# A change to a kernel

A Trainium2 kernel in Tile. Each change is traced through the code before it is run; then its result is given, and at the end why.

## The inputs

From the reference program:

~~~python
kernel_name = 'mk_seq_preln_d1_jaxref_r4_c6da50'
_drawn_inputs = setup_inputs
def setup_inputs(seed: int=0):
    np.random.seed(seed)
    _w = jnp.asarray
    def _L0_attn_setup():
        import jax, jax.numpy as jnp
        import numpy as np
        B, T, D = (4, 1024, 256)
        HD = 64
        H = D // HD
        C = 64
        key = jax.random.key(seed)
        k1, k2, k3 = jax.random.split(key, 3)
        out = jax.random.normal(k1, (B, T, D), jnp.float32)
        W_write = jax.random.normal(k2, (D, D), jnp.float32) * 0.03
        W_read = jax.random.normal(k3, (D, D), jnp.float32) * 0.03
        decay = jnp.full((H,), 4.6, jnp.float32)
        log_alpha = jnp.log(jnp.full((H,), 0.03, jnp.float32))
        return {'out': out, 'W_write': W_write, 'W_read': W_read, 'decay': decay, 'log_alpha': log_alpha}
    _L0_attn_in = _L0_attn_setup()
    def _L0_ffn_setup():
        import jax, jax.numpy as jnp
        import numpy as np
        NUM_EXPERTS = 8
        TOP_K = 2
        key = jax.random.key(seed)
        ks = jax.random.split(key, 6)
        B, S, D, F = (2, 512, 256, 1024)
        E = NUM_EXPERTS
        sd = 1.0 / np.sqrt(D)
        sf = 1.0 / np.sqrt(F)
        return {'x': jax.random.normal(ks[0], (B, S, D), dtype=jnp.float32), 'gate_w': jax.random.normal(ks[1], (E, D), dtype=jnp.float32) * sd, 'w1': jax.random.uniform(ks[2], (F, E, D), dtype=jnp.float32, minval=-sd, maxval=sd), 'b1': jax.random.uniform(ks[3], (E, F), dtype=jnp.float32, minval=-sd, maxval=sd), 'w2': jax.random.uniform(ks[4], (D, E, F), dtype=jnp.float32, minval=-sf, maxval=sf), 'b2': jax.random.uniform(ks[5], (E, D), dtype=jnp.float32, minval=-sf, maxval=sf)}
    _L0_ffn_in = _L0_ffn_setup()
    _d = {'L0_attn_out': _L0_attn_in['out'], 'L0_attn_W_write': _L0_attn_in['W_write'], 'L0_attn_W_read': _L0_attn_in['W_read'], 'L0_attn_decay': _L0_attn_in['decay'], 'L0_attn_log_alpha': _L0_attn_in['log_alpha'], 'L0_ffn_gate_w': _L0_ffn_in['gate_w'], 'L0_ffn_w1': _L0_ffn_in['w1'], 'L0_ffn_b1': _L0_ffn_in['b1'], 'L0_ffn_w2': _L0_ffn_in['w2'], 'L0_ffn_b2': _L0_ffn_in['b2']}
    _x0 = _d['L0_attn_out']
    _d['L0_attn_out'] = jax.random.normal(jax.random.fold_in(jax.random.key(seed), 1), (2, 2048, 256), dtype=_x0.dtype)
    del _x0
    return _d
def setup_inputs(seed=0):
    import zlib
    import numpy as np
    out = dict(_drawn_inputs(seed))
    spreads = {'L0_attn_decay': (4.599999904632568, 0.2), 'L0_attn_log_alpha': (-3.5065579414367676, 0.2)}
    factors = {'L0_ffn_b1': 8.0, 'L0_ffn_b2': 8.0}
    for name, (base, spread) in spreads.items():
        noise = np.random.default_rng([zlib.crc32(name.encode()), seed]).standard_normal(out[name].shape)
        drawn = base * np.exp(spread * noise) if base else spread * noise
        out[name] = jnp.asarray(drawn.astype(out[name].dtype))
    for name, factor in factors.items():
        out[name] = (out[name] * factor).astype(out[name].dtype)
    return out
~~~

## The kernel

This version passes the check below.

~~~python
from contextlib import ExitStack
import concourse.bass as bass
import concourse.tile as tile
from concourse import mybir
from concourse.ap import dram_disjoint_views
from concourse.bass import IndirectOffsetOnAxis, ds
from concourse.masks import make_identity
from concourse._compat import with_exitstack
F32 = mybir.dt.float32
I32 = mybir.dt.int32
AF = mybir.ActivationFunctionType
ALU = mybir.AluOpType
AX = mybir.AxisListType
PSUM = bass.MemoryType.PSUM
ENG = mybir.EngineType
P = 128
B, T, D = 2, 2048, 256
H, HD = 4, 64
E, F = 8, 1024
N = B * T
NC = T // P
G = 4
NG = N // (G * P)
FC = F // P
SB = 128
RB = N + SB
ROW = D + E + 1
DUMMY = E * RB
EPS = 1e-5
def full_by(q):
    return max(0, -(-(2 * G * P * (q + 1) - E * (SB - 1)) // SB))
EARLY = [0] + [full_by(q) - (full_by(q - 1) if q > 1 else 0) for q in range(1, NG - 1)]
NMAX = (2 * N + E * (SB - 1)) // SB - sum(EARLY)
NTILE = sum(EARLY) + NMAX
@with_exitstack
def block_kernel(
    ctx: ExitStack,
    tc: tile.TileContext,
    x: bass.AP,
    wwT: bass.AP,
    wrT: bass.AP,
    wr: bass.AP,
    decay: bass.AP,
    log_alpha: bass.AP,
    gateT: bass.AP,
    w1: bass.AP,
    b1: bass.AP,
    w2: bass.AP,
    b2: bass.AP,
    out: bass.AP,
    slots: bass.AP,
):
    nc = tc.nc
    keep = ctx.enter_context(tc.tile_pool(name="keep", bufs=1))
    grp = ctx.enter_context(tc.tile_pool(name="grp", bufs=2))
    chk = ctx.enter_context(tc.tile_pool(name="chk", bufs=2))
    sml = ctx.enter_context(tc.tile_pool(name="sml", bufs=2))
    tok = ctx.enter_context(tc.tile_pool(name="tok", bufs=3))
    ps_t = ctx.enter_context(tc.tile_pool(name="ps_t", bufs=1, space=PSUM))
    ps_m = ctx.enter_context(tc.tile_pool(name="ps_m", bufs=3, space=PSUM))
    ps_s = ctx.enter_context(tc.tile_pool(name="ps_s", bufs=1, space=PSUM))
    ps_y = ctx.enter_context(tc.tile_pool(name="ps_y", bufs=2, space=PSUM))
    def one(shape, dt, name):
        return keep.tile(shape, dt, name=name)
    w2_sb = one([P, E, FC * D], F32, "w2_sb")
    b1_sb = one([P, E, FC], F32, "b1_sb")
    def load_x(p):
        xin = chk.tile([P, B, D], F32, tag="xin", name=f"xin_{p}", bufs=3)
        nc.sync.dma_start(xin, x.rearrange("b t d -> t b d")[p * P : (p + 1) * P])
        return xin
    ctx.enter_context(tc.manual_schedule(engines={ENG.PE, ENG.DVE, ENG.Activation, ENG.Pool, ENG.SP}))
    wwg = one([P, 2, D + E], F32, "wwg")
    wrg = one([P, 2, D + E], F32, "wrg")
    dec = one([P, 6], F32, "dec")
    lal = one([P, 2], F32, "lal")
    wr_sb = one([P, 2, D], F32, "wr_sb")
    xins = {0: load_x(0)}
    nc.scalar.dma_start(dec, decay)
    nc.scalar.dma_start(lal, log_alpha)
    nc.sync.dma_start(wwg[:, :, :D], wwT.rearrange("(c p) o -> p c o", p=P))
    nc.scalar.dma_start(wwg[:, :, D:], gateT.rearrange("(c p) e -> p c e", p=P))
    xins[1] = load_x(1)
    nc.scalar.dma_start(wrg[:, :, :D], wrT.rearrange("(c p) o -> p c o", p=P))
    nc.scalar.dma_start(wr_sb, wr.rearrange("(c p) o -> p c o", p=P))
    def iota(t, pattern, base, step):
        nc.gpsimd.iota(t, pattern, base=base, channel_multiplier=step, allow_small_or_imprecise_dtypes=True)
        return t
    ident = one([P, P], F32, "ident")
    make_identity(nc, ident)
    expo = one([P, G], F32, "expo")
    nc.gpsimd.memset(expo, -0.5)
    age = iota(one([P, P], F32, "age"), [[1, P]], -1, -1)
    pos = iota(one([P, P], F32, "pos"), [[1, P]], 0, 0)
    left = iota(one([P, 1], F32, "left"), [[0, 1]], P - 1, -1)
    neg = one([P, 6], F32, "neg")
    nc.vector.tensor_scalar(neg, dec, -1.0, None, ALU.mult)
    mag = one([P, 6], F32, "mag")
    nc.vector.tensor_tensor(mag, dec, neg, ALU.max)
    lg = one([P, 6], F32, "lg")
    nc.scalar.activation(lg, mag, AF.Exp, scale=-1.0)
    alpha = one([P, 2], F32, "alpha")
    nc.scalar.activation(alpha, lal, AF.Exp)
    nc.vector.tensor_scalar(neg, neg, 0.0, None, ALU.max)
    nc.vector.tensor_scalar(age, age, 0.0, None, ALU.max)
    def decays():
        nc.vector.tensor_scalar(lg, lg, 1.0, None, ALU.add)
        nc.scalar.activation(lg, lg, AF.Ln)
        yield
        nc.vector.tensor_tensor(lg, lg, neg, ALU.add)
        nc.vector.tensor_scalar(lg, lg, -1.0, None, ALU.mult)
        nc.vector.tensor_scalar(g_w, lg[:, 0:H], left, None, ALU.mult)
        for h in range(H):
            nc.scalar.activation(dmask[:, h % 2, h // 2, :], age, AF.Exp, scale=lg[:, h : h + 1])
        dmask4 = dmask.rearrange("p j g c -> p (j g) c")
        nc.gpsimd.affine_select(
            out=dmask4, in_=dmask4, pattern=[[0, H], [1, P]], compare_op=ALU.is_gt,
            fill=0.0, base=0, channel_multiplier=-1,
        )
        nc.scalar.activation(g_w, g_w, AF.Exp)
        nc.scalar.activation(g_c, lg[:, 4:6], AF.Exp, scale=float(P))
        for hh in range(2):
            nc.scalar.activation(g_p[:, hh, :], pos, AF.Exp, scale=lg[:, 4 + hh : 5 + hh])
        yield
    dmask = one([P, 2, 2, P], F32, "dmask")
    g_p = one([P, 2, P], F32, "g_p")
    g_w = one([P, H], F32, "g_w")
    g_c = one([P, 2], F32, "g_c")
    ones = one([P, P], F32, "ones")
    before = one([P, P], F32, "before")
    state = one([P, B, 2, HD], F32, "state")
    pcol = one([P, 1], F32, "pcol")
    empty = one([P, ROW], F32, "empty")
    ebase, e_of, rank_e = one([P, E], F32, "ebase"), one([P, E], F32, "e_of"), one([P, E], F32, "rank_e")
    carry, taken = one([P, E], F32, "carry"), one([P, E], F32, "taken")
    jj = one([P, NMAX], F32, "jj")
    token = one([P, NC, B], F32, "token")
    not_over = one([P, E, E], F32, "not_over")
    base_e = one([P, G, E], F32, "base_e")
    def setup_rest():
        nc.gpsimd.memset(ones, 1.0)
        nc.gpsimd.memset(state, 0.0)
        iota(pcol, [[0, 1]], 0, 1)
        nc.gpsimd.memset(empty, 0.0)
        nc.gpsimd.tensor_scalar(empty[:, ROW - 1 : ROW], pcol, float(N), None, ALU.add)
        nc.scalar.dma_start(slots[DUMMY : DUMMY + SB, :], empty)
        nc.scalar.dma_start(out[N : N + SB, :], empty[:, :D])
        nc.gpsimd.memset(before, 1.0)
        nc.gpsimd.affine_select(
            out=before, in_=before, pattern=[[1, P]], compare_op=ALU.is_gt,
            fill=0.0, base=0, channel_multiplier=-1,
        )
        iota(ebase, [[RB, E]], 0, 0)
        iota(e_of, [[1, E]], 0, 0)
        iota(rank_e, [[-1, E]], E, 0)
        nc.gpsimd.tensor_copy(carry, ebase)
        nc.gpsimd.tensor_copy(taken, ebase)
        iota(jj, [[1, NMAX]], 0, 0)
        iota(token, [[P, NC], [T, B]], 0, 1)
        nc.gpsimd.memset(not_over, 1.0)
        nc.gpsimd.affine_select(
            out=not_over, in_=not_over, pattern=[[1, E], [-1, E]], compare_op=ALU.is_ge,
            fill=0.0, base=0, channel_multiplier=0,
        )
        nc.gpsimd.memset(base_e, 2.718281828459045)
        nc.scalar.dma_start(b1_sb, b1)
    slot_views = iter(dram_disjoint_views(slots, 2 * N // P + E + NTILE))
    out_views = iter(dram_disjoint_views(out, NC + NTILE))
    def behind(ins, names):
        for name in names:
            tc.add_manual_dep(
                ins.ins, name, mybir.DependencyInfo(mybir.DependencyClass.Sync, mybir.DependencyReason.DATA),
                reason="rows in DRAM",
            )
    def up_to(q, writes):
        mine = [name for group, name in writes if group <= q]
        writes[:] = [w for w in writes if w[0] > q]
        return mine
    def wide(t, k):
        return t.unsqueeze(2).to_broadcast([P, t.shape[1], k])
    def by_e(t, n):
        return t.unsqueeze(1).to_broadcast([P, n, t.shape[1]])
    def rstd_of(var, n, name):
        ve = sml.tile([P, n], F32, tag=f"ve{n}", name=f"ve_{name}")
        nc.vector.tensor_scalar(ve, var, EPS, None, ALU.add)
        r = sml.tile([P, n], F32, tag=f"rstd{n}", name=f"rstd_{name}")
        nc.gpsimd.tensor_tensor(r, ve, expo[:, :n], ALU.pow)
        return ve, r
    def shift_of(mean, r, n, name):
        nm = sml.tile([P, n], F32, tag=f"shift{n}", name=f"shift_{name}")
        nc.vector.scalar_tensor_tensor(nm, mean, -1.0, r, ALU.mult, ALU.mult)
        return nm
    gsum = one([P, E], F32, "gsum")
    ys, wks, yTs, x1s, ups, stats2, rgs, wkgs = {}, {}, {}, {}, {}, {}, {}, {}
    shifts, decayed, vs, rdTs, means = {}, {}, {}, {}, {}
    EASY = 8
    BUSY = 8
    LATE = 6
    mark = {}
    landing = []
    def group_tiles(q):
        if q not in x1s:
            x1s[q] = grp.tile([P, G, D + E], F32, tag="x1", name=f"x1_{q}")
            stats2[q] = grp.tile([P, G, 2], F32, tag="mv2", name=f"mv2_{q}")
            means[q] = grp.tile([P, G], F32, tag="mean1", name=f"mean1_{q}")
        return x1s[q], stats2[q]
    def norm_stats(p):
        xin = xins[p]
        st = sml.tile([P, B, 6], F32, tag="st", name=f"st_{p}")
        mv = sml.tile([P, B, 2], F32, tag="mv", name=f"mv_{p}", bufs=3)
        for b in range(B):
            nc.vector.bn_stats(st[:, b, :], xin[:, b, :])
            nc.vector.bn_aggr(mv[:, b, :], st[:, b, :])
        ups[p] = (mv, *rstd_of(mv[:, :, 1], B, f"a{p}"))
    def norm(p):
        xin = xins[p]
        mv, ve, rstd = ups[p]
        shift = shift_of(mv[:, :, 0], rstd, B, f"a{p}")
        ups[p] = (mv, ve, rstd, shift)
        up = sml.tile([P, B], F32, tag="up", name=f"up_{p}")
        nc.vector.tensor_scalar(up, rstd, 1.0, None, ALU.add)
        shifts[p] = (shift, up)
        if p < EASY:
            normed(p)
    def normed(p):
        xin, (mv, ve, rstd, shift) = xins[p], ups[p]
        ups[p] = (mv, ve, rstd)
        y = chk.tile([P, B, D], F32, tag="y", name=f"y_{p}", bufs=3)
        for b in range(B):
            if 0 < p < EASY:
                nc.scalar.activation(
                    y[:, b, :], xin[:, b, :], AF.Identity, bias=shift[:, b : b + 1], scale=rstd[:, b : b + 1]
                )
            else:
                nc.vector.tensor_scalar(
                    y[:, b, :], xin[:, b, :], rstd[:, b : b + 1], shift[:, b : b + 1], ALU.mult, ALU.add
                )
        wk = chk.tile([P, B, D], F32, tag="wk", name=f"wk_{p}")
        if p == 0:
            nc.gpsimd.memset(wk[0:1, :, :], 0.0)
        else:
            nc.sync.dma_start(wk[0:1, :, :], ys[p - 1][127:128, :, :])
        nc.sync.dma_start(wk[1:113, :, :], y[0:112, :, :])
        nc.sync.dma_start(wk[113:128, :, :], y[112:127, :, :])
        ys[p], wks[p] = y, wk
        if p + 2 < NC:
            xins[p + 2] = load_x(p + 2)
    def sums(p):
        q, at = p // 2, 2 * (p % 2)
        xin, (shift, up) = xins.pop(p), shifts.pop(p)
        x1, _ = group_tiles(q)
        for b in range(B):
            nc.scalar.activation(
                x1[:, at + b, :D], xin[:, b, :], AF.Identity, bias=shift[:, b : b + 1], scale=up[:, b : b + 1]
            )
    def gate_parts(p):
        mv, ve, rstd = ups[p]
        at = 2 * (p % 2)
        nc.gpsimd.tensor_copy(means[p // 2][:, at : at + B], mv[:, :, 0])
        std1 = sml.tile([P, B], F32, tag="std1", name=f"std1_{p}", bufs=3)
        nc.vector.tensor_tensor(std1, ve, rstd, ALU.mult)
        nc.vector.tensor_scalar(std1, std1, 1.0, None, ALU.add)
        ups[p] = std1
    def transposes(p):
        yT = chk.tile([P, B, 2, P + 1], F32, tag="yT", name=f"yT_{p}")
        pt = ps_t.tile([P, B, 2, P], F32, tag="pt", name=f"pt_{p}")
        for b in range(B):
            for c in range(2):
                nc.tensor.transpose(pt[:, b, c, :], ys[p][:, b, c * P : (c + 1) * P], ident)
        if p == 0:
            nc.gpsimd.memset(yT[:, :, :, 0:1], 0.0)
            nc.vector.tensor_copy(yT[:, :, :, 1:], pt)
        else:
            nc.scalar.copy(yT[:, :, :, 0:1], yTs[p - 1][:, :, :, P : P + 1])
            nc.scalar.copy(yT[:, :, :, 1:], pt)
        yTs[p] = yT
    def scaled_reads(p):
        if p:
            rg = chk.tile([P, B, 2, P], F32, tag="rg", name=f"rg_{p}", bufs=1)
            nc.vector.tensor_tensor(
                rg, yTs[p][:, :, :, 1:], g_p.unsqueeze(1).to_broadcast([P, B, 2, P]), ALU.mult
            )
            rgs[p] = rg
    def scaled_writes(p):
        if p < NC - 1:
            wkg = chk.tile([P, B, H, HD], F32, tag="wkg", name=f"wkg_{p}", bufs=1)
            wk = wks[p].rearrange("p b (h d) -> p b h d", h=H)
            if p < EASY:
                for h in range(H):
                    nc.scalar.activation(wkg[:, :, h], wk[:, :, h], AF.Identity, scale=g_w[:, h : h + 1])
            else:
                for b in range(B):
                    nc.vector.tensor_tensor(
                        wkg[:, b], wk[:, b], g_w.unsqueeze(2).to_broadcast([P, H, HD]), ALU.mult
                    )
            wkgs[p] = wkg
    def second_stats(p):
        q, at = p // 2, 2 * (p % 2)
        x1, mv2 = group_tiles(q)
        st2 = sml.tile([P, B, 6], F32, tag="st2", name=f"st2_{p}")
        for b in range(B):
            nc.vector.bn_stats(st2[:, b, :], x1[:, at + b, :D])
            nc.vector.bn_aggr(mv2[:, at + b, :], st2[:, b, :])
    def decay_state(p):
        decayed[p] = chk.tile([P, B, 2, HD], F32, tag="decayed", name="decayed", bufs=1)
        if p < EASY:
            for hh in range(2):
                nc.scalar.activation(decayed[p][:, :, hh], state[:, :, hh], AF.Identity, scale=g_c[:, hh : hh + 1])
            return
        nc.gpsimd.tensor_tensor(
            decayed[p], state, g_c.unsqueeze(1).unsqueeze(3).to_broadcast([P, B, 2, HD]), ALU.mult
        )
    def result(p):
        q, at = p // 2, 2 * (p % 2)
        x1, _ = group_tiles(q)
        for b in range(B):
            pool, tag = (ps_y, "py") if p + 1 < BUSY else (ps_m, "pm")
            pO = pool.tile([P, D + E], F32, tag=tag, name=f"pO_{p}_{b}")
            for c in range(2):
                nc.tensor.matmul(
                    pO, lhsT=rdTs[p][:, c, b * P : (b + 1) * P], rhs=wrg[:, c, :], start=(c == 0), stop=(c == 1)
                )
            nc.vector.tensor_tensor(x1[:, at + b, :], x1[:, at + b, :], pO, ALU.add)
            if b == B - 1:
                rows = next(out_views)[:N].rearrange("(b t) d -> t b d", b=B)
                row_write = nc.sync.dma_start(rows[p * P : (p + 1) * P], x1[:, at : at + B, :D])
                landing.append((q, row_write.ins.name))
                second_stats(p)
            yield
    def attention(p):
        q, at = p // 2, 2 * (p % 2)
        first, last = p == 0, p == NC - 1
        x1, _ = group_tiles(q)
        yT = yTs[p]
        if not last:
            norm(p + 1)
        for b in range(B):
            pv = ps_m.tile([P, D + E], F32, tag="pm", name=f"pv_{p}_{b}")
            for c in range(2):
                nc.tensor.matmul(pv, lhsT=yT[:, b, c, 1:], rhs=wwg[:, c, :], start=(c == 0), stop=(c == 1))
            v = chk.tile([P, D + E], F32, tag="v", name=f"v_{p}_{b}")
            mark[0] = nc.scalar.copy(v, pv).ins.name
            vs[b] = v
        pS = ps_s.tile([P, 2, 512], F32, tag="pS", name=f"pS_{p}")
        for b in range(B):
            for hh in range(2):
                for j in range(2):
                    r = slice(j * HD, (j + 1) * HD)
                    nc.tensor.matmul(
                        pS[:, j, (2 * b + hh) * P : (2 * b + hh + 1) * P],
                        lhsT=yT[r, b, hh, 0:P], rhs=yT[r, b, hh, 1:], start=True, stop=True,
                    )
        A = chk.tile([P, 2, B, 2 * P], F32, tag="A", name=f"A_{p}", bufs=1)
        nc.vector.tensor_tensor(
            A, pS.rearrange("p j (b g) -> p j b g", b=B),
            dmask.rearrange("p j g c -> p j (g c)").unsqueeze(2).to_broadcast([P, 2, B, 2 * P]), ALU.mult,
        )
        if not last and p + 1 >= EASY:
            normed(p + 1)
        if not last:
            decay_state(p)
        yield
        scaled_writes(p)
        if first:
            gate_products()
            yield
            yield
        else:
            yield from result(p - 1)
        if not last:
            transposes(p + 1)
            sums(p + 1)
        gate_parts(p)
        std1 = ups.pop(p)
        for b in range(B):
            nc.vector.tensor_scalar(x1[:, at + b, D:], vs[b][:, D:], std1[:, b : b + 1], None, ALU.mult)
        yield
        pR = ps_s.tile([P, 2, 512], F32, tag="pS", name=f"pR_{p}")
        for b in range(B):
            to = slice(b * P, (b + 1) * P)
            if not first:
                for hh in range(2):
                    for j in range(2):
                        r = slice(j * HD, (j + 1) * HD)
                        nc.tensor.matmul(
                            pR[r, hh, to], lhsT=state[r, b, hh, :], rhs=rgs[p][r, b, hh, :], start=True, stop=False,
                        )
            for hh in range(2):
                for j in range(2):
                    hs = slice((2 * hh + j) * HD, (2 * hh + j + 1) * HD)
                    nc.tensor.matmul(
                        pR[j * HD : (j + 1) * HD, hh, to], lhsT=vs[b][:, hs], rhs=A[:, j, b, hh * P : (hh + 1) * P],
                        start=first, stop=True,
                    )
        rdT = chk.tile([P, 2, B * P], F32, tag="rdT", name=f"rdT_{p}", bufs=1)
        mark[0] = nc.scalar.copy(rdT, pR[:, :, : B * P]).ins.name
        rdTs[p] = rdT
        if not last:
            pW = ps_m.tile([P, B, 2, HD], F32, tag="pm", name=f"pW_{p}")
            for b in range(B):
                for hh in range(2):
                    for j in range(2):
                        h = 2 * hh + j
                        nc.tensor.matmul(
                            pW[j * HD : (j + 1) * HD, b, hh, :], lhsT=wkgs[p][:, b, h, :],
                            rhs=vs[b][:, h * HD : (h + 1) * HD], start=True, stop=True,
                        )
            scaled_reads(p + 1)
            nc.vector.tensor_tensor(state, decayed.pop(p), pW, ALU.add)
        yield
        if p + 2 < NC:
            norm_stats(p + 2)
        yield
        yield
    turn = [0]
    filled = []
    def to_slots(q, index, rows):
        put = nc.gpsimd.indirect_dma_start(
            out=next(slot_views), out_offset=IndirectOffsetOnAxis(ap=index, axis=0), in_=rows, in_offset=None,
        )
        behind(put, [mark[0]])
        filled.append((q, put.ins.name))
    def route(q):
        early = 2 * q + 2 < BUSY
        easy = nc.gpsimd if early else nc.vector
        x1, mv2 = x1s[q], stats2[q]
        _, rstd2 = rstd_of(mv2[:, :, 1], G, f"b{q}")
        yield
        yield
        yield
        pay = grp.tile([P, G, ROW], F32, tag="pay", name=f"pay_{q}")
        def mat(name):
            return sml.tile([P, G, E], F32, tag=name, name=f"{name}_{q}")
        def col(name):
            return sml.tile([P, G], F32, tag=name, name=f"{name}_{q}")
        pL, pr, mx = mat("pL"), mat("pr"), col("mx")
        off = col("off")
        nc.vector.tensor_tensor(off, means[q], mv2[:, :, 0], ALU.subtract)
        nc.vector.tensor_tensor(pL, wide(off, E), by_e(gsum, G), ALU.mult)
        nc.vector.tensor_tensor(pL, x1[:, :, D:], pL, ALU.add)
        nc.vector.tensor_tensor(pL, pL, wide(rstd2, E), ALU.mult)
        shift2 = shift_of(mv2[:, :, 0], rstd2, G, f"b{q}")
        def payload(i):
            nc.scalar.activation(
                pay[:, i, 0:D], x1[:, i, :D], AF.Identity, bias=shift2[:, i : i + 1], scale=rstd2[:, i : i + 1]
            )
        nc.vector.tensor_reduce(mx, pL, AX.X, ALU.max)
        payload(0)
        yield
        eq, oh0, oh1, ohs, sm = mat("eq"), mat("oh0"), mat("oh1"), mat("ohs"), col("sm")
        def pick(src, oh):
            nc.vector.tensor_tensor(eq, src, wide(mx, E), ALU.is_equal)
            nc.vector.tensor_tensor(eq, eq, by_e(rank_e, G), ALU.mult)
            nc.vector.tensor_reduce(sm, eq, AX.X, ALU.max)
            nc.vector.tensor_tensor(oh, by_e(rank_e, G), wide(sm, E), ALU.is_equal)
        nc.vector.tensor_tensor(pr, pL, wide(mx, E), ALU.subtract)
        payload(1)
        pick(pL, oh0)
        yield
        if early:
            nc.scalar.activation(pr, pr, AF.Exp)
        else:
            nc.gpsimd.tensor_tensor(pr[:, : G // 2], base_e[:, : G // 2], pr[:, : G // 2], ALU.pow)
        payload(2)
        nc.vector.scalar_tensor_tensor(ohs, oh0, -1e30, pL, ALU.mult, ALU.add)
        nc.vector.tensor_reduce(mx, ohs, AX.X, ALU.max)
        pick(ohs, oh1)
        nc.vector.tensor_tensor(ohs, oh0, oh1, ALU.add)
        yield
        payload(3)
        nc.vector.tensor_copy(
            pay[:, :, ROW - 1 : ROW], token[:, 2 * q : 2 * q + 2, :].rearrange("p c b -> p (c b)").unsqueeze(2)
        )
        if not early:
            nc.gpsimd.tensor_tensor(pr[:, G // 2 :], base_e[:, G // 2 :], pr[:, G // 2 :], ALU.pow)
        yield
        for _ in range(2):
            yield
        pK = ps_m.tile([P, 2, G * E], F32, tag="pm", name=f"pK_{q}")
        nc.tensor.matmul(pK[:, 0, :], lhsT=before, rhs=ohs.rearrange("p g e -> p (g e)"), start=True, stop=True)
        nc.tensor.matmul(pK[:, 1, :], lhsT=ones, rhs=ohs.rearrange("p g e -> p (g e)"), start=True, stop=True)
        cnt = sml.tile([P, 2, G * E], F32, tag="cnt", name=f"cnt_{q}")
        nc.vector.tensor_reduce(sm, pr, AX.X, ALU.add)
        nc.vector.reciprocal(sm, sm)
        nc.vector.tensor_tensor(pr, pr, wide(sm, E), ALU.mult)
        nc.vector.tensor_tensor(pay[:, :, D : D + E], pr, ohs, ALU.mult)
        nc.vector.tensor_copy(cnt, pK)
        yield
        while turn[0] < q:
            yield
        for i in range(G):
            es = slice(i * E, (i + 1) * E)
            easy.tensor_tensor(cnt[:, 0, es], cnt[:, 0, es], carry, ALU.add)
            easy.tensor_tensor(carry, carry, cnt[:, 1, es], ALU.add)
        yield
        at = cnt[:, 0, :].rearrange("p (g e) -> p g e", e=E)
        slot_i = sml.tile([P, 2, G], I32, tag="slot_i", name=f"slot_i_{q}")
        for k, oh in enumerate((oh0, oh1)):
            nc.vector.tensor_tensor(oh, oh, at, ALU.mult)
            slot = sml.tile([P, G], F32, tag=f"slot{k}", name=f"slot_{q}_{k}")
            nc.vector.tensor_reduce(slot, oh, AX.X, ALU.add)
            nc.vector.tensor_copy(slot_i[:, k, :], slot)
            if k == 0:
                yield
        numbers = dispatch(q) if q < NG - 1 else dispatch_rest()
        for k in range(2):
            for i in range(G):
                to_slots(q, slot_i[:, k, i : i + 1], pay[:, i, :])
                yield
                next(numbers, None)
        yield from numbers
        turn[0] = q + 1
        tiles.extend(found)
        found.clear()
    tiles, found = [], []
    def whole(n_f, n, name):
        upto = sml.tile([P, E], F32, tag="upto", name=f"upto_{name}")
        sofar = sml.tile([P, E, E], F32, tag="sofar", name=f"sofar_{name}")
        nc.vector.tensor_tensor(sofar, by_e(n_f, E), not_over, ALU.mult)
        nc.vector.tensor_reduce(upto, sofar, AX.X, ALU.add)
        yield
        origin = sml.tile([P, E], F32, tag="origin", name=f"origin_{name}")
        nc.vector.tensor_tensor(origin, upto, n_f, ALU.subtract)
        nc.vector.scalar_tensor_tensor(origin, origin, -float(SB), taken, ALU.mult, ALU.add)
        tmp = sml.tile([P, n, E], F32, tag=f"tmp{n}", name=f"tmp_{name}", bufs=1)
        pick = sml.tile([P, n, E], F32, tag=f"pick{n}", name=f"pick_{name}", bufs=1)
        nc.vector.tensor_tensor(tmp, wide(jj[:, :n], E), by_e(upto, n), ALU.is_ge)
        ef = sml.tile([P, n], F32, tag=f"ef{n}", name=f"ef_{name}", bufs=1)
        nc.vector.tensor_reduce(ef, tmp, AX.X, ALU.add)
        nc.vector.tensor_tensor(pick, wide(ef, E), by_e(e_of, n), ALU.is_equal)
        yield
        nc.vector.tensor_tensor(tmp, pick, by_e(origin, n), ALU.mult)
        row = sml.tile([P, n], F32, tag=f"row{n}", name=f"row_{name}", bufs=1)
        nc.vector.tensor_reduce(row, tmp, AX.X, ALU.add)
        nc.vector.scalar_tensor_tensor(row, jj[:, :n], float(SB), row, ALU.mult, ALU.add)
        return ef, row, pick
    def dispatch(q):
        n = EARLY[q]
        if not n:
            return
        n_i = sml.tile([P, E], I32, tag="n_i", name=f"n_i_{q}")
        n_f = sml.tile([P, E], F32, tag="n_f", name=f"n_f_{q}")
        nc.vector.tensor_tensor(n_i, carry, taken, ALU.subtract)
        nc.vector.tensor_scalar(n_i, n_i, SB.bit_length() - 1, None, ALU.logical_shift_right)
        nc.vector.tensor_copy(n_f, n_i)
        yield
        ef, row, pick = yield from whole(n_f, n, str(q))
        t_e = one([P, n], I32, f"t_e_{q}")
        t_row = one([P, n], I32, f"t_row_{q}")
        hot = one([P, n, E], F32, f"hot_{q}")
        nc.vector.tensor_copy(t_row, row)
        nc.vector.tensor_copy(t_e, ef)
        yield
        nc.vector.tensor_copy(hot, pick)
        got = sml.tile([P, E], F32, tag="got", name=f"got_{q}")
        nc.vector.tensor_reduce(got, pick.rearrange("p n e -> p e n"), AX.X, ALU.add)
        nc.vector.scalar_tensor_tensor(taken, got, float(SB), taken, ALU.mult, ALU.add)
        found.extend((t_e[0:1, j : j + 1], t_row[0:1, j : j + 1], hot[:, j, :], q) for j in range(n))
    def dispatch_rest():
        gap_i = one([P, E], I32, "gap_i")
        nc.vector.tensor_copy(gap_i, carry)
        n_i, n_f = one([P, E], I32, "n_i"), one([P, E], F32, "n_f")
        nc.vector.tensor_tensor(n_i, carry, taken, ALU.subtract)
        nc.vector.tensor_scalar(n_i, n_i, SB - 1, None, ALU.add)
        nc.vector.tensor_scalar(n_i, n_i, SB.bit_length() - 1, None, ALU.logical_shift_right)
        nc.vector.tensor_copy(n_f, n_i)
        for e in range(E):
            at = load(gap_i[0:1, e : e + 1], ENG.SP, DUMMY - SB)
            filled.append((NG - 1, nc.sync.dma_start(next(slot_views)[ds(at, SB), :], empty).ins.name))
        yield
        ef, row, _ = yield from whole(n_f, NMAX, "rest")
        yield
        act = one([P, NMAX], F32, "act")
        nc.vector.tensor_scalar(act, ef, float(E), None, ALU.is_lt)
        nc.vector.scalar_tensor_tensor(row, row, -float(DUMMY), act, ALU.add, ALU.mult)
        nc.vector.tensor_scalar(ef, ef, float(E - 1), None, ALU.min)
        tile_e, tile_row = one([P, NMAX], I32, "tile_e"), one([P, NMAX], I32, "tile_row")
        nc.vector.tensor_scalar(tile_row, row, float(DUMMY), None, ALU.add)
        nc.vector.tensor_copy(tile_e, ef)
        yield
        hot = one([P, NMAX, E], F32, "hot")
        nc.vector.tensor_tensor(hot, wide(ef, E), by_e(e_of, NMAX), ALU.is_equal)
        found.extend(
            (tile_e[0:1, j : j + 1], tile_row[0:1, j : j + 1], hot[:, j, :], NG - 1) for j in range(NMAX)
        )
    got, ready = {}, {}
    stream = {"asked": 0, "piece": 0}
    due = []
    added = []
    def load(src, engine, most):
        _, (value,) = nc.values_load_multi_w_load_instructions(
            src, [engine], min_val=0, max_val=most, bass_reorder=False
        )
        return value
    def ask(t):
        e_at, row_at, _, q = tiles[t]
        r0, ev = load(row_at, ENG.SP, DUMMY), load(e_at, ENG.SP, E - 1)
        b2c = tok.tile([P, D], F32, tag="b2c", name=f"b2c_{t}", bufs=4)
        nc.sync.dma_start(b2c, b2[ds(ev, 1), :].to_broadcast([P, D]))
        w1c = tok.tile([P, 2, F], F32, tag="w1c", name=f"w1c_{t}", bufs=4)
        nc.sync.dma_start(
            w1c.rearrange("p c f -> p (c f)"), w1.rearrange("e p n -> (e p) n")[ds(ev * P, P), :]
        )
        xg = tok.tile([P, ROW], F32, tag="xg", name=f"xg_{t}", bufs=4)
        behind(nc.sync.dma_start(xg, next(slot_views)[ds(r0, SB), :]), up_to(q, filled))
        got[t] = (xg, b2c, w1c)
    def ask_on(upto):
        while stream["asked"] < min(upto, len(tiles)):
            ask(stream["asked"])
            stream["asked"] += 1
    def prepare(t):
        e_at, _, hot, _ = tiles[t]
        xg, b2c, w1c = got.pop(t)
        px = ps_t.tile([P, 2, SB], F32, tag="pt", name=f"px_{t}")
        for c in range(2):
            nc.tensor.transpose(px[:, c, :], xg[:, c * P : (c + 1) * P], ident)
        xT = tok.tile([P, 2, SB], F32, tag="xT", name=f"xT_{t}", bufs=2)
        nc.vector.tensor_copy(xT, px)
        yield
        ev = load(e_at, ENG.DVE, E - 1)
        b1c = tok.tile([P, FC], F32, tag="b1c", name=f"b1c_{t}")
        nc.vector.tensor_copy(b1c.unsqueeze(1), b1_sb[:, ds(ev, 1), :])
        at = load(e_at, ENG.PE, E - 1)
        yield
        cw = tok.tile([P, E], F32, tag="cw", name=f"cw_{t}", bufs=2)
        nc.vector.tensor_tensor(cw, xg[:, D : D + E], hot, ALU.mult)
        wt = tok.tile([P, 1], F32, tag="wt", name=f"wt_{t}")
        nc.vector.tensor_reduce(wt, cw, AX.X, ALU.add)
        dest = tok.tile([P, 1], I32, tag="dest", name=f"dest_{t}", bufs=6)
        nc.vector.tensor_copy(dest, xg[:, ROW - 1 : ROW])
        ready[t] = dict(xT=xT, b1c=b1c, w1c=w1c, at=at, wt=wt, dest=dest, b2c=b2c)
    LAG = 3
    coming = []
    def second(t, fc, hT):
        r = ready[t]
        if fc == 0:
            r["py"] = ps_y.tile([P, D + E], F32, tag="py", name=f"py_{t}")[:, :D]
        nc.tensor.matmul(
            r["py"], lhsT=hT, rhs=w2_sb[:, ds(r["at"], 1), fc * D : (fc + 1) * D].rearrange("p a d -> p (a d)"),
            start=(fc == 0), stop=(fc == FC - 1),
        )
        if fc == FC - 1:
            yo = tok.tile([P, D], F32, tag="yo", name=f"yo_{t}")
            nc.vector.tensor_tensor(yo, r["py"], r["b2c"], ALU.add)
            nc.vector.tensor_scalar(yo, yo, r["wt"], None, ALU.mult)
            add = nc.gpsimd.indirect_dma_start(
                out=next(out_views), out_offset=IndirectOffsetOnAxis(ap=r["dest"], axis=0),
                in_=yo, in_offset=None, compute_op=ALU.add,
            )
            behind(add, up_to(tiles[t][3], landing) + added)
            added[:] = [add.ins.name]
            del ready[t]
    def piece():
        t, fc = divmod(stream["piece"], FC)
        if t >= len(tiles):
            return False
        if t not in ready:
            ask_on(t + 1)
            if not coming:
                coming.append(prepare(t))
            for _ in coming.pop():
                pass
        if fc == 1:
            ask_on(t + 4)
        if fc >= 3 and t + 1 < len(tiles) and t + 1 not in ready:
            ask_on(t + 2)
            if not coming:
                coming.append(prepare(t + 1))
            if next(coming[0], True):
                coming.pop()
        r = ready[t]
        ph = ps_m.tile([P, SB], F32, tag="pm", name=f"ph_{t}_{fc}")
        for c in range(2):
            nc.tensor.matmul(
                ph, lhsT=r["w1c"][:, c, fc * P : (fc + 1) * P], rhs=r["xT"][:, c, :],
                start=(c == 0), stop=(c == 1),
            )
        hT = tok.tile([P, SB], F32, tag="hT", name=f"hT_{t}_{fc}", bufs=6)
        mark[0] = nc.scalar.activation(hT, ph, AF.Gelu_apprx_tanh, bias=r["b1c"][:, fc : fc + 1]).ins.name
        due.append((t, fc, hT))
        while len(due) > LAG:
            second(*due.pop(0))
        stream["piece"] += 1
        return True
    start = decays()
    norm_stats(0)
    next(start)
    norm(0)
    transposes(0)
    norm_stats(1)
    next(start)
    sums(0)
    setup_rest()
    for c in range(2):
        nc.vector.tensor_scalar(wrg[:, c, :D], wrg[:, c, :D], alpha[:, c : c + 1], None, ALU.mult)
    STEPS = 7
    routing = []
    def advance():
        routing[:] = [r for r in routing if next(r, routing) is not routing]
    def pieces_by(p, k):
        n = 0.0
        for q, count in enumerate(EARLY):
            share = (p * STEPS + k + 1 - (2 * q + LATE) * STEPS) / (2 * STEPS)
            n += count * FC * min(max(share, 0), 1)
        return int(n)
    def gate_products():
        pg = ps_m.tile([P, 3, E], F32, tag="pm", name="pg")
        for m in range(2):
            for c in range(2):
                nc.tensor.matmul(
                    pg[:, m, :], lhsT=wr_sb[:, c, m * P : (m + 1) * P], rhs=wwg[:, c, D:], start=(c == 0), stop=(c == 1)
                )
        for c in range(2):
            nc.tensor.matmul(pg[:, 2, :], lhsT=ones, rhs=wwg[:, c, D:], start=(c == 0), stop=(c == 1))
        for m in range(2):
            nc.vector.tensor_scalar(wrg[:, m, D:], pg[:, m, :], alpha[:, m : m + 1], None, ALU.mult)
        nc.vector.tensor_copy(gsum, pg[:, 2, :])
    for p in range(NC):
        if p < E // 2:
            es = slice(2 * p, 2 * p + 2)
            nc.scalar.dma_start(w2_sb[:, es, :], w2.rearrange("e p n -> p e n")[:, es, :])
        for k, _ in enumerate(attention(p)):
            if p % 2 == 0 and p and k == 2:
                routing.insert(0, route(p // 2 - 1))
            todo = pieces_by(p, k) - stream["piece"]
            if p < BUSY:
                advance()
            for i in range(todo):
                piece()
                if p >= BUSY and (i % 2 == 0 or i == todo - 1):
                    advance()
        if p % 2 and p >= BUSY:
            while routing:
                advance()
        ask_on(stream["piece"] // FC + 2)
    for _ in result(NC - 1):
        piece()
    routing.append(route(NG - 1))
    while piece():
        advance()
        if not routing:
            ask_on(stream["piece"] // FC + 4)
    while routing:
        advance()
    while piece():
        pass
    while due:
        second(*due.pop(0))
def kernel(
    L0_attn_out, L0_attn_W_write, L0_attn_W_read, L0_attn_decay, L0_attn_log_alpha,
    L0_ffn_gate_w, L0_ffn_w1, L0_ffn_b1, L0_ffn_w2, L0_ffn_b2,
):
    import numpy as np
    import concourse.bacc as bacc
    from concourse.bass_utils import run_bass_kernel_spmd
    def by_pair(a):
        return np.repeat(np.asarray(a).reshape(2, 2).T, HD, axis=0)
    decay = np.asarray(L0_attn_decay)
    w1 = np.asarray(L0_ffn_w1).transpose(1, 2, 0).reshape(E, 2, P, F).transpose(0, 2, 1, 3)
    w2 = np.asarray(L0_ffn_w2).transpose(1, 2, 0).reshape(E, FC, P, D).transpose(0, 2, 1, 3)
    ins = {
        "x": L0_attn_out,
        "wwT": np.asarray(L0_attn_W_write).T,
        "wrT": np.asarray(L0_attn_W_read).T,
        "wr": L0_attn_W_read,
        "decay": np.concatenate([np.broadcast_to(decay, (P, H)), by_pair(decay)], axis=1),
        "log_alpha": by_pair(L0_attn_log_alpha),
        "gateT": np.asarray(L0_ffn_gate_w).T,
        "w1": w1.reshape(E, P, 2 * F),
        "b1": np.asarray(L0_ffn_b1).reshape(E, FC, P).transpose(2, 0, 1),
        "w2": w2.reshape(E, P, FC * D),
        "b2": L0_ffn_b2,
    }
    nc = bacc.Bacc("TRN2", target_bir_lowering=False, num_devices=1)
    arrays, args = {}, []
    for name, a in ins.items():
        a = np.ascontiguousarray(a)
        arrays[f"in_{name}"] = a
        args.append(nc.dram_tensor(f"in_{name}", a.shape, mybir.dt.from_np(a.dtype), kind="ExternalInput").ap())
    out = nc.dram_tensor("out_0", (N + SB, D), F32, kind="ExternalOutput").ap()
    slots = nc.dram_tensor("slots", (DUMMY + SB, ROW), F32, kind="Internal").ap()
    with tile.TileContext(nc) as tc:
        block_kernel(tc, *args, out, slots)
    r = run_bass_kernel_spmd(nc, [arrays], core_ids=[0])
    return r.results[0]["out_0"][:N].reshape(B, T, D)
~~~

## The check

Each version is built for the chip and then run in the instruction-level simulator with its race detector on. The run must end, and the outputs must be finite and agree with the reference within bounds. A version can fail by a data race, a semaphore race, a deadlock, NaN or inf, wrong values, a read of memory that it has not written, or a refusal by the build. The simulator fills memory that was never written with NaN and refuses most reads of bytes that still belong to an earlier tile. Tile gives a tile its slot at its first write; tiles of one tag take their slots in the order in which the code first writes them, while other ready work may be reordered; a deadlock over slots is found when the kernel is built. The race detector takes semaphore waits and drains, with what follows from them, as order. Queue order serves between TensorE's matmuls and transposes, except in the row-tile case below; on another engine it does not order a compute instruction's write after an earlier compute instruction's read, whatever the distance. It also counts as data races, when nothing orders them, two engines on one PSUM bank and 32-partition quadrant, reads included; two matmuls from different row tiles of one tiling mode into one bank and quadrant; and two Pool instructions in which different Q7 cores both read or both write the same 16 partitions, the cores being counted from each operand's start partition. A wait on an engine's compute instruction covers its earlier compute instructions. Most reads of SBUF or PSUM bytes last written under another tensor's name are refused, padding included.

## Change 1, to the kernel above

~~~diff
--- before.py
+++ after.py
@@ -180,9 +180,9 @@
     def by_e(t, n):
         return t.unsqueeze(1).to_broadcast([P, n, t.shape[1]])
     def rstd_of(var, n, name):
-        ve = sml.tile([P, n], F32, tag=f"ve{n}", name=f"ve_{name}")
+        ve = sml.tile([P, n], F32, tag=f"ve{n}", name=f"ve_{name}", bufs=3)
         nc.vector.tensor_scalar(ve, var, EPS, None, ALU.add)
-        r = sml.tile([P, n], F32, tag=f"rstd{n}", name=f"rstd_{name}")
+        r = sml.tile([P, n], F32, tag=f"rstd{n}", name=f"rstd_{name}", bufs=3)
         nc.gpsimd.tensor_tensor(r, ve, expo[:, :n], ALU.pow)
         return ve, r
     def shift_of(mean, r, n, name):
@@ -276,7 +276,7 @@
     def scaled_reads(p):
         if p:
             rg = chk.tile([P, B, 2, P], F32, tag="rg", name=f"rg_{p}", bufs=1)
-            nc.vector.tensor_tensor(
+            (nc.gpsimd if p < EASY else nc.vector).tensor_tensor(
                 rg, yTs[p][:, :, :, 1:], g_p.unsqueeze(1).to_broadcast([P, B, 2, P]), ALU.mult
             )
             rgs[p] = rg
@@ -356,6 +356,8 @@
         )
         if not last and p + 1 >= EASY:
             normed(p + 1)
+        if p + 2 < NC:
+            norm_stats(p + 2)
         if not last:
             decay_state(p)
         yield
@@ -407,8 +409,6 @@
             scaled_reads(p + 1)
             nc.vector.tensor_tensor(state, decayed.pop(p), pW, ALU.add)
         yield
-        if p + 2 < NC:
-            norm_stats(p + 2)
         yield
         yield
     turn = [0]
~~~

### Trace

1. The hunks in order.
- `rstd_of`: tags `ve2`, `ve4`, `rstd2`, `rstd4` in `sml` go from 2 to 3 slots.
- `scaled_reads`: the product into `rg` goes to Pool for p = 1..7 and stays on DVE from 8. It touches `rg` (one slot), `yT` and `g_p`.
- `attention`: `norm_stats(p + 2)` enters before `decay_state(p)`.
- `attention`: the old call near the end goes. It touches `xin`, `st`, `mv`, `ve2`, `rstd2` and `ups`.

2. Extra slots. Each added slot holds 2 or 4 floats per partition, so growth is tiny, but how full is SBUF? Rough totals in bytes: `keep` about 84,000 (`w2_sb` is 65,536), `grp` 17,000, `chk` 34,000, `tok` 50,000 (`w1c` is 32,768), `sml` 5,000 to 8,000. That is near 193,000, against about 212,900 usable according to the Trainium skill's SBUF page. The margin is far above 5 KiB.

3. Does `xins[p + 2]` exist at the new place? `normed(p)` ends with `xins[p + 2] = load_x(p + 2)`. For p = 0, `norm(0)` ran `normed(0)` before the loop, so `xin_2` is loaded. For p = 7, `normed(7)` ran inside `norm(7)` in attention(6) and loaded `xin_9`. For p = 8, `normed(8)` ran in attention(7) and loaded `xin_10`. For p = 13, `xin_15` came from `normed(13)`. For p = 14 and 15 the guard skips the call.

4. Could that load wait on something later? `xin` has 3 slots; `xin_{p+2}` replaces `xin_{p-1}`, whose last reader `sums(p - 1)` was issued in attention(p - 2), or before the loop for p = 1. Attention(p) issues `xin_{p+3}` through `normed(p + 1)`, replacing `xin_p`, already read by `sums(p)`. No slot cycle arises.

5. `mv`, with `bufs=3`. At the new call `mv_p` is still live, since `gate_parts(p)` comes after two later yields, and `mv_{p+1}` is live too. `mv_{p+2}` is the third. At p = 0 the live set is 0, 1, 2. At p = 1, `mv_3` takes the slot of `mv_0`, whose copy in `gate_parts(0)` was issued in attention(0). At p = 13, `mv_15` replaces `mv_12`, also finished.

6. `ve2` and `rstd2`. `gate_parts(p)` reads both through `nc.vector.tensor_tensor(std1, ve, rstd, ALU.mult)`, after the new first write of `ve_{p+2}`. Would two slots have formed a cycle? Yes, as that write would await a later DVE instruction; the new `bufs=3` gives the third slot, and what it recycles is `ve_{p-1}`, last read in `gate_parts(p - 1)`. `rstd` gets the third slot too, and its earlier readers in `normed` and `sums` are issued sooner. `st` has two slots and is consumed at once by `bn_aggr`.

7. `shift2` keeps two slots and is not written by `norm_stats`; `norm(p + 1)` writes it as before. `ups`: `norm_stats(p + 2)` stores a 3-tuple, and `norm(p + 2)` unpacks three. `gate_parts(p)` also unpacks three, since `normed(p)` has already dropped the shift. In the later range, `normed(p + 1)` precedes the new call and uses another key.

8. `ve4` and `rstd4` belong to `route`; one more slot only relaxes their reuse.

9. Is the Pool product legal? `rg`, `yTs[p]` and `g_p` are all fp32 SBUF tiles, with no PSUM operand. The free shape is [2, 2, 128] on every side, and mult is an ordinary elementwise operation. Its operands all start at partition 0 and span 128, so core k handles 16k to 16k+15 as in the neighbouring full-width Pool instructions. The one-partition memset of `wk` also uses partition 0 with core 0.

10. Who writes the inputs? ScalarE writes `g_p` in `decays`; `transposes(p + 1)` fills `yT_{p+1}`, including column 0, one step before. Only columns from 1 are read. Tile tracks both cross-engine reads.

11. `rg` has one slot. In attention(p) the `pR_p` matmuls reading `rg_p` are issued before `scaled_reads(p + 1)`, so Pool's write depends backward on PE. At the change of engine, `rg_8` on DVE follows PE's reads of `rg_7`. `yT` gains a Pool reader, issued before its slot returns two chunks later.

12. Could Pool block? Its new neighbours are `pow`, the mean copies, carry additions and `to_slots`, which waits on `mark[0]`, an already issued ScalarE instruction. Every dependency points backward in program order, so no cycle forms. Values are unchanged, and the yields remain seven, so piece and routing counts stand.

13. Weighed together, the riskiest new access is the early write of `ve_{p+2}` and `rstd_{p+2}` while chunk p's are live; `bufs=3` in `rstd_of` closes it. No fault was found, so the forecast is a pass.

Verdict before the run: it passes the check (chance of passing: 91 in 100).

### Result

The version passed the check.

## Why change 1 passed

A near version deadlocked:

~~~text
DeadlockException: Deadlock detected!
Tile ve_a2_266 (needed by I-267, InstTensorScalarPtr from kernel.py::184) is waiting for a slot of tag 've2' of pool 'sml' (bufs=2); all of that tag's slots are held by ve_a0_149, ve_a1_182.
Tile pv_1_1_346 (needed by I-347, InstMatmult from kernel.py::339) is waiting for a slot of tag 'pm' of pool 'ps_m' (bufs=3); all of that tag's slots are held by pW_0_315, pg_278, pv_1_0_341.
If the tiles on a line above must be live at the same time, raise bufs= for their tag or give some of them another tag.
  line 781, in kernel: with tile.TileContext(nc) as tc:
~~~

From that version to this one:

~~~diff
--- before.py
+++ after.py
@@ -181,7 +181,7 @@
         return t.unsqueeze(1).to_broadcast([P, n, t.shape[1]])
     def rstd_of(var, n, name):
-        ve = sml.tile([P, n], F32, tag=f"ve{n}", name=f"ve_{name}")
+        ve = sml.tile([P, n], F32, tag=f"ve{n}", name=f"ve_{name}", bufs=3)
         nc.vector.tensor_scalar(ve, var, EPS, None, ALU.add)
-        r = sml.tile([P, n], F32, tag=f"rstd{n}", name=f"rstd_{name}")
+        r = sml.tile([P, n], F32, tag=f"rstd{n}", name=f"rstd_{name}", bufs=3)
         nc.gpsimd.tensor_tensor(r, ve, expo[:, :n], ALU.pow)
         return ve, r
~~~

The weak place is the new early call `norm_stats(p + 2)`, which calls `rstd_of` and so first writes `ve_a{p+2}` before `gate_parts(p)` has been issued. `gate_parts(p)` still reads chunk p's values in `nc.vector.tensor_tensor(std1, ve, rstd, ALU.mult)`, and chunk p+1's are live too. Three `ve2` tiles must therefore exist at once, and the line with `tag=f"ve{n}"` and `bufs=3` gives exactly three. From p = 1 on, the slot reused is that of chunk p-1, whose `gate_parts` was issued in the previous attention call. `rstd2` has the same third slot.

The near version differs only in these two `bufs=3`. Its message names the pair: `ve_a2_266`, needed by I-267, waits for a slot of `ve2` (bufs=2) held by `ve_a0_149` and `ve_a1_182`. The release of `ve_a0` needs `gate_parts(0)`, a later instruction on the same engine, DVE, whose scheduled order is kept. The second line, `pv_1_1_346` waiting for `pm`, is likely a consequence: `pW_0_315` and `pg_278` are read by DVE instructions behind I-267.

The deciding rule, slots given at first write in code order and a slot cycle found at build, comes from the check's text and the message.

On a chip. No chip run of this version is shown, and a pass in the simulator leaves that open.

The trace in hindsight. The forecast was right. Step 6 decided it: it asked whether two slots would form a cycle, answered yes for the right reader, and closed on `bufs=3`; the near run confirms that for `ve2`. Two slots for `rstd2` alone were not run.

Step 5 is false in one count: "`gate_parts(p)` comes after two later yields". Three come between: the one after `decay_state(p)`, then two from `result(p - 1)`, or two plain ones at p = 0. Its conclusion about `mv` stands, and the three slots of `mv` suffice.

Step 6 is false in one reader: it counts `sums` among the readers of `rstd`. `sums` reads `shift` and `up`; the readers of `rstd` before `gate_parts` are in `norm` (`shift_of` and `up`) and in `normed`. All of these are issued sooner as well, so its conclusion stands.

The pass settles, for the simulator, the doubts on the Pool product into `rg`, its order against the `pR` matmuls, and the space total. No step rested on left-out lines.

To carry over. When a producer call is moved earlier in a software-pipelined loop, list for each tag it writes the tiles whose last reader is still to be issued at the new place, the new one included, and compare that count with `bufs`. If the last reader stands later on the same engine as the new write, and `manual_schedule` keeps that engine's order, one slot too few is a build-time deadlock.
